# A change to a kernel

A Trainium2 kernel in raw Bass. Each change is traced through the code before it is run; then its result is given, and at the end why.

## The inputs

From the reference program:

~~~python
kernel_name = 'mk_xattn_ffn_d1_seqx_r4_ab06d1'
~~~

The reference program's inputs, by name, type and shape:

~~~text
x: float32 [4, 1024, 256]
ctx_1024: float32 [4, 64, 256]
mask_Bx1xSxS2_ik1: int32 [4, 1, 1024, 64]
L0_xattn_Wq: float32 [256, 256]
L0_xattn_bq: float32 [256]
L0_xattn_Wk: float32 [256, 16]
L0_xattn_bk: float32 [16]
L0_xattn_Wv: float32 [256, 16]
L0_xattn_bv: float32 [16]
L0_xattn_Wo: float32 [256, 256]
L0_xattn_bo: float32 [256]
L0_ffn_mix_kernel: float32 [3, 256]
L0_ffn_W1: float32 [9, 256, 64]
L0_ffn_b1: float32 [9, 64]
L0_ffn_W2: float32 [9, 64, 256]
L0_ffn_b2: float32 [9, 256]
L0_ffn_Wo1: float32 [256, 64]
L0_ffn_bo1: float32 [64]
L0_ffn_Wo2: float32 [64, 9]
L0_ffn_bo2: float32 [9]
L0_ffn_gamma: float32 [256]
L0_ffn_beta: float32 [256]
~~~

## The kernel

This version passes the check below. Parts that the changes do not touch are left out, as marked.

~~~python
from contextlib import ExitStack
import numpy as np
import concourse.bass as bass
from concourse import mybir
F32 = mybir.dt.float32
F32R = mybir.dt.float32r
BF16 = mybir.dt.bfloat16
I32 = mybir.dt.int32
ALU = mybir.AluOpType
ACT = mybir.ActivationFunctionType
AX = mybir.AxisListType
P = 128
B, S, D = 4, 1024, 256
# ... lines 14 to 16 left out
CH = 512
NJ = S // CH
NT = CH // P
KD = D // P
NPAIR = H // 2
NM = 5
EPS = 1e-5
# ... lines 24 to 62 left out
def layer_program(nc, x, ctx, mask, Wq, bq, Wk, bk, Wv, bv, Wo, bo, mixk, W1, b1, W2, b2,
                  Wo1, bo1, Wo2, bo2, gamma, beta, consts, out):
    with ExitStack() as stack:
        def sb(name, shape, dt=F32):
            return stack.enter_context(nc.sbuf_tensor(name, shape, dt))
        def sem(name):
            return stack.enter_context(nc.semaphore(name))
# ... lines 70 to 83 left out
        bos, gms, bts = sb("bos", [P, D]), sb("gms", [P, D]), sb("bts", [P, D])
# ... lines 85 to 89 left out
        halfneg = sb("halfneg", [P, NT])
# ... lines 91 to 103 left out
        ln2 = ln_buffers("2")
        ln3 = ln_buffers("3")
# ... lines 106 to 118 left out
        x1 = sb("x1", [P, NJ, NT, D])
        xh2 = sb("xh2", [P, NJ, NT, D])
# ... lines 121 to 136 left out
        x1b = sb("x1b", [P, NJ, NT, D])
        xh2f = sb("xh2f", [P, NT, D])
        y = sb("y", [P, NT, D])
        bc32 = y[:, 0, :].rearrange("p (c n) -> p c n", c=KD)
        ps = stack.enter_context(nc.psum_tensor("ps", [P, 8, CH], F32))
# ... lines 142 to 163 left out
        s_ln3s, s_ln3h, s_ln3p = sem("ln3_stats"), sem("ln3_halves"), sem("ln3_var_parts")
        s_ln3v, s_ln3r, s_ln3 = sem("ln3_var"), sem("ln3_rstd"), sem("ln3_done")
# ... lines 166 to 182 left out
        s_xmh, s_xml = sem("mixed_hi"), sem("mixed_lo")
        s_f, s_fa, s_fv = sem("ffn_slot_filled"), sem("ffn_slot_read_by_act"), sem("ffn_slot_read_by_dve")
        s_gsum, s_gmax, s_gcand, s_oh = sem("gate_sum"), sem("gate_max"), sem("gate_cand"), sem("onehot")
        s_x1b, s_yg, s_yo = sem("x1_plus_beta"), sem("times_gamma"), sem("out_ready")
# ... lines 187 to 192 stand in the diff
            return b * per_row + n
        xr = x.rearrange("b (j k p) d -> p b j k d", p=P, k=NT)
        outr = out.rearrange("b (j k p) d -> p b j k d", p=P, k=NT)
        mr = mask.rearrange("b o (j k p) s -> p (b o) j k s", p=P, k=NT)
        SPREAD_BANKS = (0, 1, 4, 5)
        def quarter(g):
            return slice(32 * g, 32 * g + 32)
        def half_rows(a):
            return slice(64 * a, 64 * a + 64)
        def banks_for_max(n, f):
# ... lines 203 to 208 stand in the diff
                self.s_f, self.s_fa, self.s_fv, self.s_hh, self.s_hl = filled, read_by_act, read_by_dve, hi_done, lo_done
            def filled(self, b, j, use):
                return self.count(b, j, NU, self.uses.index(use) + 1)
            def read_by_act(self, b, j, n):
                return self.count(b, j, NFA, n)
            def read_by_dve(self, b, j, n):
                return self.first + self.count(b, j, NFV, n)
# ... lines 216 to 221 stand in the diff
                return at(b, NJ * per, j * per + n)
            def bank(self, j, use):
                return 6 + (j * NU + self.uses.index(use)) % 2
            def h(self, m, rows=slice(0, P)):
                return hs[rows, m, :]
            def selected(self, m, r):
                return hs[0:r, m, :] if m < 4 else h4s[0:r, :]
            def hi(self, m, r):
                return hmh[0:r, m, :]
            def lo(self, m, r):
                return hml[0:r, m, :]
            def x(self, k):
                return xh2f[:, k, :]
        class BehindSteps(Usual):
# ... lines 236 to 244 stand in the diff
                return n
            def bank(self, j, use):
                return self.banks[use]
            def h(self, m, rows=slice(0, P)):
                return e[rows, m, :]
            def selected(self, m, r):
                return e[0:r, m, :] if m < 4 else e[0:r, 5, :]
            def hi(self, m, r):
                return lhh[0:r, m, :] if m < 4 else xTh[0:r, 0, :]
            def lo(self, m, r):
                return qr[0:r, m, :] if m < KD else lhl[0:r, m - KD, :] if m < 4 else xTl[0:r, 0, :]
            def x(self, k):
                return xh2[:, 1, k, :]
        usual, last = Usual(s_f, s_fa, s_fv, s_hh, s_hl), Last(s_lf, s_lfa, s_lfv, s_lhh, s_lhl)
        behind = BehindSteps(s_f, s_fa, s_fv, s_hh, s_hl)
        last_y = xin[:, 1]
        def rows_of(m):
            return P if m < 4 else DM + NPATH
        block = stack.enter_context(nc.Block())
        @block.sync
        def _(sp):
            def load(dst, src, s):
                sp.dma_start(dst, src).then_inc(s, 16)
# ... lines 268 to 279 left out
            def store(b, j):
                sp.wait_ge(s_yo, 1 + at(b, NJ, j + 1))
                sp.dma_start(outr[:, b, j], y[:, :, :]).then_inc(s_out[j], 16)
# ... lines 283 to 315 left out
            for half in range(2):
                sp.wait_ge(s_lyo, half + 1)
                h = slice(2 * half, 2 * half + 2)
                sp.dma_start(outr[:, B - 1, 1, h], last_y[:, h, :]).then_inc(s_out[1], 16)
            sp.wait_ge(s_out[0], 16 * B)
            sp.wait_ge(s_out[1], 16 + 16 * (B - 1) + 32)
        @block.tensor
        def _(pe):
# ... lines 324 to 380 left out
            def wq(b, j, bank, first_f=False):
# ... lines 382 to 386 left out
                for m in range(KD):
                    ms = slice(m * P, (m + 1) * P)
                    two_pass(ps[:, bank + m, :], (lambda k: wqh[:, k, ms], lambda k: wql[:, k, ms]), lambda k: xTh[:, k, :])
                    third_pass(ps[:, bank + m, :], lambda k: wqh[:, k, ms], lambda k: xTl[:, k, :]).then_inc(s_qp, 1)
# ... lines 391 to 442 left out
            def pv(b, j, front, f):
# ... lines 444 to 448 left out
                for half in range(2):
                    pe.wait_ge(s_e, at(b, NJ * 4, j * 4 + 2 * half + 2))
# ... lines 451 to 467 left out
            def project_out(b, j, tiles):
                pe.wait_ge(s_oT, at(b, 2 * NJ, 2 * j + tiles[0] // 2 + 1))
                for k in tiles:
                    for c in range(KD):
                        mm = nc.tensor.matmul(ps[:, k // 2, (k % 2) * D:(k % 2 + 1) * D], osb[:, c, k * P:(k + 1) * P],
                                              wo[:, c, :], start=(c == 0), stop=(c == KD - 1))
                mm.then_inc(s_wo, 1)
            def t2(b, j, bank=0):
                pe.wait_ge(s_x1, at(b, 2 * NJ, 2 * (j + 1)))
                pe.wait_ge(s_ln2, at(b, NJ, j + 1))
                for c in range(KD):
                    for k in range(NT):
                        mm = nc.tensor.transpose(ps[:, bank + c, k * P:(k + 1) * P], xh2[:, j, k, c * P:(c + 1) * P], ident)
                    mm.then_inc(s_x2p, 1)
            def take_slot(b, j, use, L):
                if L is last:
                    if use == "h4":
                        pe.wait_ge(s_x2T, at(b, NJ * KD, NJ * KD))
                        pe.wait_ge(s_oT, at(b, 2 * NJ, 2 * NJ))
                    elif use[:3] == "rep":
                        pe.wait_ge(L.s_fa, min(int(use[3]) + 2, NFA))
                    elif use == "w2a":
# ... lines 490 to 499 stand in the diff
                        if act:
                            pe.wait_ge(L.s_fa, at(b, NJ * NFA, reads))
                        else:
                            pe.wait_ge(L.s_fv, L.first + at(b, NJ * NFV, reads))
                return ps[:, L.bank(j, use), :]
            def w1(b, j, m, L=usual):
                o = take_slot(b, j, f"h{m}", L)
                js, ms = slice(j * CH, (j + 1) * CH), slice(m * P, (m + 1) * P)
# ... lines 508 to 511 left out
            def gate(b, j, L=usual):
                o = take_slot(b, j, "gate", L)
# ... lines 514 to 518 left out
            def rep(b, j, m, L=usual):
                o = take_slot(b, j, f"rep{m}", L)
                if m == 0:
                    pe.wait_ge(s_oh, at(b, NJ, j + 1))
                for k in range(NT):
                    ks = slice(k * P, (k + 1) * P)
                    for a in range(2):
                        p = 2 * m + a
                        if p < NPATH:
                            sel = oh[:, k, p:p + 1].broadcast_to([P, DM])
                            mm = nc.tensor.matmul(o[a * DM:(a + 1) * DM, ks], sel, ident_b, start=True, stop=True)
                        else:
                            mm = nc.tensor.matmul(o[DM:, ks], oh[:, k, :], ident_b,
# ... lines 532 to 540 stand in the diff
                    if terms == "hi":
                        if k == 0:
                            pe.wait_ge(L.s_hh, L.count(b, j, NM, m + 1))
                        nc.tensor.matmul(o, L.hi(m, r)[:, ks], w2h[0:r, m, :], start=(m == 0), stop=False)
                        nc.tensor.matmul(o, L.hi(m, r)[:, ks], w2l[0:r, m, :], start=False, stop=False)
                    else:
# ... lines 547 to 553 stand in the diff
                    w2_product(b, j, k, "hi", L)
                    w2_product(b, j, k, "lo", L)
            def step(n, front, f, after, late=None):
                banks = banks_for_max(n, f)
# ... lines 558 to 596 left out
                elif front:
# ... lines 598 to 607 left out
                    rep(*f, 4)
                if n:
                    project_out(*n, (2, 3))
                if f and front:
# ... lines 612 to 624 stand in the diff
            t1(0, 0, 6)
            keys()
            pe.wait_ge(s_wqh, 1)
            pe.wait_ge(s_wql, 1)
# ... lines 629 to 637 left out
            for r in range(1, B - 1):
                step((r, 0), (r, 1), (r - 1, 0), (r + 1, 0), (0, 1) if r == 1 else None)
                step((r, 1), (r + 1, 0), (r - 1, 1), (r + 1, 1))
            step((B - 1, 0), (B - 1, 1), (B - 2, 0), None)
            step((B - 1, 1), None, (B - 2, 1), None)
            f0, f1 = (B - 1, 0), (B - 1, 1)
            w1(*f0, 0, behind)
            w1(*f0, 4, behind)
# ... lines 646 to 665 left out
        def _(act):
            def load(dst, src, s):
                act.dma_start(dst, src).then_inc(s, 16)
# ... lines 669 to 687 left out
            def copies_t1(b, j, bank, first=False, mask_bank=2):
# ... lines 689 to 692 left out
                for c in range(KD):
                    act.wait_ge(s_xTp, at(b, NJ * KD, j * KD + c + 1))
                    nc.scalar.activation(xTh[:, c, :], ps[:, bank + c, :], ACT.Copy).then_inc(s_xTh, 1)
                if first:
                    mask_copy(b, j, mask_bank)
            def q_copy(b, j, bank):
# ... lines 699 to 701 left out
                for m in range(KD):
                    act.wait_ge(s_qp, at(b, NJ * KD, j * KD + m + 1))
                    nc.scalar.activation(q[:, m, :], ps[:, bank + m, :], ACT.Identity, bias=bqs[:, m:m + 1]).then_inc(s_q, 1)
# ... lines 705 to 708 left out
            def softmax_exp(b, j, half):
                act.wait_ge(s_dn, at(b, NJ, j))
                for i in (2 * half, 2 * half + 1):
                    act.wait_ge(s_st, at(b, NJ * NPAIR, j * NPAIR + 2 * i + 2))
                    bank = 2 + 2 * (i % 2)
                    nc.scalar.activation(e[:, 2 * i:2 * i + 2, :], ps[:, bank:bank + 2, :], ACT.Exp).then_inc(s_e, 1)
            def pv_copy(b, j):
                act.wait_ge(s_o, at(b, NJ, j + 1))
                act.wait_ge(s_wo, at(b, 2 * NJ, 2 * j))
                nc.scalar.activation(osb[:, :, :], ps[:, 0:2, :], ACT.Copy).then_inc(s_osb, 1)
            def copy_t2(b, j, bank=0):
                act.wait_ge(s_xm, at(b, NJ * KD, 0))
                for c in range(KD):
                    act.wait_ge(s_x2p, at(b, NJ * KD, j * KD + c + 1))
                    nc.scalar.activation(x2T[:, c, 1 + j * CH:1 + (j + 1) * CH], ps[:, bank + c, :], ACT.Copy).then_inc(s_x2T, 1)
            def layernorm1_apply(b, j):
                act.wait_ge(s_xTp, at(b, NJ * KD, j * KD))
                act.wait_ge(s_ln1b, at(b, NJ, j + 1))
                for k in range(NT // 2 if (b, j) == (0, 0) else NT):
                    a = nc.scalar.activation(xh1[:, k, :], xin[:, j, k, :], ACT.Identity,
                                             bias=ln1[5][:, k:k + 1], scale=ln1[7][:, k:k + 1])
                a.then_inc(s_ln1, 1)
            def layernorm2_apply(b, j):
                act.wait_ge(s_ln2b, at(b, NJ, j + 1))
                for k in range(NT):
                    a = nc.scalar.activation(xh2[:, j, k, :], x1[:, j, k, :], ACT.Identity,
                                             bias=ln2[5][:, k:k + 1], scale=ln2[7][:, k:k + 1])
# ... lines 736 to 744 left out
            def hidden(b, j, m, L=usual):
                act.wait_ge(L.s_f, L.filled(b, j, f"h{m}"))
                bank = L.bank(j, f"h{m}")
                if L is not last and m == 0:
                    act.wait_ge(s_hl, 1 + at(b, NJ * NM, j * NM))
                if m == 4:
                    if L is last:
                        act.wait_ge(s_dn, at(b, NJ, NJ))
                        act.wait_ge(s_f, usual.filled(b, 0, "gate"))
                    nc.scalar.activation(L.h(4, slice(0, DM)), ps[0:DM, bank, :], ACT.Identity, bias=b1s[0:DM, 4:5])
                    nc.scalar.activation(thT[DM:, :], ps[DM:, bank, :], ACT.Tanh, bias=b1s[DM:, 4:5]).then_inc(L.s_fa, 1)
                else:
                    nc.scalar.activation(L.h(m), ps[:, bank, :], ACT.Identity, bias=b1s[:, m:m + 1]).then_inc(L.s_fa, 1)
            def keep_xh2(b, j):
                act.wait_ge(s_yg, 1 + at(b, NJ, j))
                nc.scalar.activation(xh2f[:, :, :], xh2[:, j], ACT.Copy).then_inc(s_xh2f, 1)
            def selected_hi(b, j, m, L=usual):
                act.wait_ge(L.s_fv, L.read_by_dve(b, j, m + 2))
                r = rows_of(m)
                nc.scalar.activation(L.hi(m, r), L.selected(m, r), ACT.Copy).then_inc(L.s_hh, 1)
# ... lines 765 to 831 left out
            step((B - 1, 0), (B - 1, 1), (B - 2, 0), None)
            step((B - 1, 1), None, (B - 2, 1), None)
            f0, f1 = (B - 1, 0), (B - 1, 1)
            hidden(*f0, 0, behind)
            hidden(*f0, 4, behind)
            hidden(*f0, 1, behind)
            mixed_hi(*f1)
            hidden(*f0, 2, behind)
            hidden(*f0, 3, behind)
            keep_xh2(*f0)
            selected_hi(*f0, 0, behind)
            hidden(*f1, 4, last)
            selected_hi(*f0, 1, behind)
            hidden(*f1, 0, last)
            selected_hi(*f0, 2, behind)
            hidden(*f1, 1, last)
            selected_hi(*f0, 3, behind)
            selected_hi(*f0, 4, behind)
            hidden(*f1, 2, last)
# ... lines 851 to 856 stand in the diff
            def memsets():
                v.memset(x2T[:, :, 0:1], 0.0).then_inc(s_fv, 1)
                v.memset(x2T[:, :, S + 1:S + 2], 0.0)
                v.memset(oh[:, :, :], 0.0)
            def transposed_context_copied():
                dve.wait_ge(s_setup_pe, 1)
                for a in range(2):
                    ins = v.tensor_copy(ctxT[:, :, :, a, :], ps[:, 3, :].rearrange("p (c b s) -> p c b s", c=KD, b=B))
# ... lines 865 to 869 left out
            def keys():
                dve.wait_ge(s_setup_pe, 2)
                v.tensor_scalar(krep[:, :, :], ps[:, 4, 0:B * SK].rearrange("p (b s) -> p b s", b=B), bks[:, 0:1],
                                float(DK) ** -0.5, ALU.add, ALU.mult).then_inc(s_setup_v, 1)
            def values():
                dve.wait_ge(s_setup_pe, 3)
                v.tensor_tensor(vall[:, :, :], ps[:, 1, 0:B * DK].rearrange("p (b d) -> p b d", b=B),
                                bvs[:, :].rearrange("p (b d) -> p b d", b=1).broadcast_to([P, B, DK]),
                                ALU.add).then_inc(s_setup_v, 1)
            def wq_lo():
                dve.wait_ge(s_wqh, 1)
                v.tensor_tensor(wql[:, :, :], wq32, wqh[:, :, :].bitcast(F32), ALU.subtract).then_inc(s_wql, 1)
            def first_layernorm1_upper():
                dve.wait_ge(s_ln1b, 1)
                for k in range(NT // 2, NT):
                    a = v.tensor_scalar(xh1[:, k, :], xin[:, 0, k, :], ln1[7][:, k:k + 1], ln1[5][:, k:k + 1], ALU.mult, ALU.add)
                a.then_inc(s_ln1d, 1)
            def layernorm2_apply(b, j):
                dve.wait_ge(s_ln2b, at(b, NJ, j + 1))
                for k in range(NT):
                    a = v.tensor_scalar(xh2[:, j, k, :], x1[:, j, k, :], ln2[7][:, k:k + 1], ln2[5][:, k:k + 1], ALU.mult, ALU.add)
                a.then_inc(s_ln2, 1)
            def ffn_weights_lo():
                dve.wait_ge(s_w1h, 1)
                v.tensor_tensor(w1l[:, :, :], w1_32, w1h[:, :, :].bitcast(F32), ALU.subtract).then_inc(s_w1l, 1)
                dve.wait_ge(s_w2h, 1)
                v.tensor_tensor(w2l[:, 0:4, :], w2_32[:, 0:4, :], w2h[:, 0:4, :].bitcast(F32), ALU.subtract)
                r = DM + NPATH
                v.tensor_tensor(w2l[0:r, 4, :], w2_32[0:r, 4, :], w2h[0:r, 4, :].bitcast(F32),
# ... lines 899 to 942 stand in the diff
                c = at(b, NJ, j + 1)
                dve.wait_ge(s_x[j], at(b, 16, 16))
                stats(lambda k: xin[:, j, k, :], ln1, (s_ln1s, s_ln1h, s_ln1p, s_ln1v), c, -1.0)
                dve.wait_ge(s_m[j], at(b, 16, 16))
                dve.wait_ge(s_mTp, at(b, NJ, j))
                v.tensor_scalar(mb[:, :, :, :], min_[:, j].rearrange("p k (a s) -> p k a s", a=1).broadcast_to([P, NT, 2, SK]),
                                0, MASKED, ALU.is_equal, ALU.mult).then_inc(s_mb, 1)
            def x_lo(b, j, bank):
                dve.wait_ge(s_qp, at(b, NJ * KD, j * KD))
                for c in range(KD):
                    dve.wait_ge(s_xTh, at(b, NJ * KD, j * KD + c + 1))
                    a = v.tensor_tensor(xTl[:, c, :], ps[:, bank + c, :], xTh[:, c, :].bitcast(F32), ALU.subtract)
# ... lines 955 to 966 left out
            def split_max(b, j):
# ... lines 968 to 971 left out
                v.tensor_tensor(nm[:, :, :, H:2 * H], maxima, nm[:, :, :, 0:H], ALU.subtract).then_inc(s_nm, 1)
            def invert(b, j):
                dve.wait_ge(s_dn, at(b, NJ, j + 1))
                v.reciprocal(rD[:, :], ps[:, 2, 0:P]).then_inc(s_inv, 1)
# ... lines 976 to 979 left out
                v.scalar_tensor_tensor(out=rDs[:, :], in0=rDs[:, :].bitcast(F32), scalar=cst[:, C_LO:C_LO + 1], in1=rD[:, :],
                                       op0=ALU.mult, op1=ALU.add).then_inc(s_rd, 1)
            def attn_normalise(b, j):
                dve.wait_ge(s_bc, at(b, NJ, j + 1))
                dve.wait_ge(s_osb, at(b, NJ, j + 1))
                for half in range(2):
                    h, banks = slice(2 * half * P, 2 * (half + 1) * P), slice(SPREAD_BANKS[2 * half], SPREAD_BANKS[2 * half] + 2)
                    o = osb[:, :, h].rearrange("p c (k t) -> p k c t", k=2)
                    v.tensor_tensor(o, o, ps[:, banks, 0:KD * P].rearrange("p k (c t) -> p k c t", c=KD),
                                    ALU.mult).then_inc(s_oT, 1)
            def x1_stats(b, j, half):
# ... lines 991 to 993 left out
                dve.wait_ge(s_wo, at(b, 2 * NJ, 2 * j + half + 1))
                v.tensor_tensor(x1[:, j, h, :], ps[:, half, :].rearrange("p (k d) -> p k d", d=D), x1[:, j, h, :],
                                ALU.add).then_inc(s_x1, 1)
                dve.wait_ge(s_x1, at(b, 2 * NJ, 2 * j + half + 1))
                row_stats(lambda k: x1[:, j, k, :], ln2, (2 * half, 2 * half + 1)).then_inc(s_ln2s, 1)
                if half:
                    variance(ln2, (s_ln2s, s_ln2h, s_ln2p, s_ln2v), c, 2 * c, -1.0)
            def mix(b, j, last, sems):
                dve.wait_ge(s_x2T, at(b, NJ * KD, (j + 1) * KD))
                for c in range(KD):
# ... lines 1004 to 1010 left out
                    v.tensor_scalar(xm[:, c, m], x2T[:, c, t:t + last], mks[:, 0, c:c + 1], None, ALU.mult).then_inc(sems[0], 1)
                    dve.wait_ge(sems[0], n)
                    v.scalar_tensor_tensor(out=xm[:, c, m], in0=x2T[:, c, t + 1:t + 1 + last], scalar=mks[:, 1, c:c + 1],
                                           in1=xm[:, c, m], op0=ALU.mult, op1=ALU.add).then_inc(sems[1], 1)
                    dve.wait_ge(sems[1], n)
                    v.scalar_tensor_tensor(out=xm[:, c, m], in0=x2T[:, c, t + 2:t + 2 + last], scalar=mks[:, 2, c:c + 1],
                                           in1=xm[:, c, m], op0=ALU.mult, op1=ALU.add).then_inc(sems[2], 1)
# ... lines 1018 to 1021 left out
            def last_column(b):
                col = slice(CH - 1, CH)
                dve.wait_ge(s_x2T, at(b, NJ * KD, NJ * KD))
                v.tensor_tensor(edge[:, :, :], x2T[:, :, CH - 1:CH + 2], mks[:, :, :].rearrange("p t c -> p c t"),
                                ALU.mult).then_inc(s_edge, 1)
                dve.wait_ge(s_edge, b + 1)
                v.tensor_reduce(xm[:, :, col], edge[:, :, :], AX.X, ALU.add).then_inc(s_xm, KD)
                dve.wait_ge(s_xm, at(b, NJ * KD, KD))
                dve.wait_ge(s_earlyl, at(b, KD, KD))
                v.tensor_copy(xmh[:, :, col], xm[:, :, col]).then_inc(s_xmh, KD)
                dve.wait_ge(s_xmh, at(b, NJ * KD, KD))
                v.tensor_tensor(xml[:, :, col], xm[:, :, col], xmh[:, :, col].bitcast(F32), ALU.subtract).then_inc(s_xml, KD)
            def mixed_lo(b, j):
                for c in range(KD):
                    dve.wait_ge(s_xmh, at(b, NJ * KD, j * KD + c + 1))
                    js = slice(j * CH, (j + 1) * CH)
                    v.tensor_tensor(xml[:, c, js], xm[:, c, :], xmh[:, c, js].bitcast(F32), ALU.subtract).then_inc(s_xml, 1)
            def argmax(b, j, L=usual):
                bank = L.bank(j, "gate")
                c = at(b, NJ, j + 1)
                dve.wait_ge(L.s_f, L.filled(b, j, "gate"))
                scores, found = [ps[:, bank, i * NT * NPATH:(i + 1) * NT * NPATH].rearrange("p (k n) -> p k n", n=NPATH)
                                 for i in range(2)]
                v.tensor_tensor(scores, scores, bo2s[:, :].rearrange("p (k n) -> p k n", k=1).broadcast_to([P, NT, NPATH]),
                                ALU.add).then_inc(s_gsum, 1)
                dve.wait_ge(s_gsum, c)
                v.tensor_reduce(gmax[:, :], scores, AX.X, ALU.max).then_inc(s_gmax, 1)
                dve.wait_ge(s_gmax, c)
                iota = cst[:, C_IO:C_IO + NPATH].rearrange("p (k n) -> p k n", k=1).broadcast_to([P, NT, NPATH])
                def per_tile(t):
                    return t[:, :].rearrange("p (k n) -> p k n", n=1).broadcast_to([P, NT, NPATH])
                v.tensor_tensor(found, scores, per_tile(gmax), ALU.is_ge).then_inc(s_gcand, 1)
                dve.wait_ge(s_gcand, at(b, 2 * NJ, 2 * j + 1))
                v.tensor_tensor(found, found, iota, ALU.mult).then_inc(s_gcand, 1)
                dve.wait_ge(s_gcand, at(b, 2 * NJ, 2 * j + 2))
                v.tensor_reduce(gidx[:, :], found, AX.X, ALU.min).then_inc(L.s_fv, 1)
                dve.wait_ge(L.s_fv, L.read_by_dve(b, j, 1))
                v.tensor_tensor(oh[:, :, 0:NPATH], iota, per_tile(gidx), ALU.is_equal).then_inc(s_oh, 1)
            def select(b, j, m, L=usual):
                dve.wait_ge(L.s_fa, L.read_by_act(b, j, min(m + 2, NFA)))
                dve.wait_ge(L.s_f, L.filled(b, j, f"rep{m}"))
# ... lines 1063 to 1087 stand in the diff
            def step(n, front, f, after, late=None):
                banks = banks_for_max(n, f)
                if after:
                    layernorm1_stats(*after)
                if n and n == (0, 0):
                    ffn_weights_lo()
                if late and f:
                    last_column(late[0])
                elif late:
# ... lines 1097 to 1106 left out
                if f:
                    argmax(*f)
# ... lines 1109 to 1118 left out
                if f:
# ... lines 1120 to 1124 left out
                    select(*f, 3)
                    select(*f, 4)
# ... lines 1127 to 1138 left out
                        split_max(*front)
                    if n:
                        x1_stats(*n, 0)
                        x1_stats(*n, 1)
# ... lines 1143 to 1160 stand in the diff
            first_layernorm1_upper()
            memsets()
            key_weights_repeated()
            wq_lo()
# ... lines 1165 to 1169 left out
            for r in range(1, B - 1):
                step((r, 0), (r, 1), (r - 1, 0), (r + 1, 0), (0, 1) if r == 1 else None)
                step((r, 1), (r + 1, 0), (r - 1, 1), (r + 1, 1))
# ... lines 1173 to 1212 stand in the diff
            g.memset(halfneg[:, :], -0.5).then_inc(s_init, 1)
            g.memset(spare[:, 0:1], 0.0).then_inc(s_yg, 1)
            g.memset(spare[:, 1:2], 0.0).then_inc(s_yo, 1)
            g.memset(spare[:, 2:3], 0.0).then_inc(s_out[1], 16)
            g.memset(spare[:, 3:4], 0.0).then_inc(s_hl, 1)
            def operands(b):
                pool.wait_ge(s_st, at(b, NJ * NPAIR, 0))
                g.tensor_tensor(kmx[:, :].rearrange("p (h s) -> p h s", h=4), krep[:, bass.ds(b, 1), :].broadcast_to([P, 4, SK]),
                                cst[:, C_D4:C_D4 + 4 * SK].rearrange("p (h s) -> p h s", h=4), ALU.mult).then_inc(s_km, 1)
                g.tensor_tensor(kst[:, :].rearrange("p (h s) -> p h s", h=2), krep[:, bass.ds(b, 1), :].broadcast_to([P, 2, SK]),
                                cst[:, C_D2:C_D2 + 2 * SK].rearrange("p (h s) -> p h s", h=2), ALU.mult).then_inc(s_km, 1)
            def value_operand(b):
# ... lines 1225 to 1227 left out
                g.tensor_tensor(vd[:, :].rearrange("p (h d) -> p h d", h=2), vall[:, bass.ds(b, 1), :].broadcast_to([P, 2, DK]),
                                cst[:, C_VM:C_VM + 32].rearrange("p (h d) -> p h d", h=2), ALU.mult).then_inc(s_km, 1)
            def rstd(ln, s_v, s_r, c):
                pool.wait_ge(s_v, c)
                g.tensor_tensor(ln[7][:, :], ln[6][:, :], halfneg[:, :], ALU.pow).then_inc(s_r, 1)
            def rstd1(b, j):
# ... lines 1234 to 1236 left out
                g.tensor_tensor(ln1[5][:, :], ln1[3][:, :], ln1[7][:, :], ALU.mult).then_inc(s_ln1b, 1)
            def rstd2(b, j):
# ... lines 1239 to 1241 left out
                g.tensor_tensor(ln2[5][:, :], ln2[3][:, :], ln2[7][:, :], ALU.mult).then_inc(s_ln2b, 1)
            def add_bo(b, j, f):
                if f:
                    pool.wait_ge(s_x1b, at(f[0], NJ, f[1] + 1))
# ... lines 1246 to 1249 left out
            def add_beta(b, j):
                pool.wait_ge(s_yo, at(b, NJ, j))
                for k in range(NT):
                    a = g.tensor_tensor(x1b[:, j, k], x1[:, j, k], bts[:, :], ALU.add)
                a.then_inc(s_x1b, 1)
            def mixed_lo(b, j):
                for c in range(KD):
                    pool.wait_ge(s_xmh, at(b, NJ * KD, j * KD + c + 1))
                    js = slice(j * CH, (j + 1) * CH)
                    g.tensor_tensor(xml[:, c, js], xm[:, c, :], xmh[:, c, js].bitcast(F32), ALU.subtract).then_inc(s_xml, 1)
            def early_mixed_lo(b):
                for c in range(KD):
                    pool.wait_ge(s_earlyh, at(b, KD, c + 1))
                    js = slice(0, CH - 1)
                    g.tensor_tensor(xml[:, c, js], xm[:, c, js], xmh[:, c, js].bitcast(F32), ALU.subtract).then_inc(s_earlyl, 1)
            def finish(b, j):
                c = at(b, NJ, j + 1)
                pool.wait_ge(s_ln3, c)
                pool.wait_ge(s_out[1 - j], at(b, 16, 16))
                for k in range(NT):
                    a = g.tensor_tensor(y[:, k], xh2f[:, k], gms[:, :], ALU.mult)
                a.then_inc(s_yg, 1)
                pool.wait_ge(s_yg, 1 + c)
                pool.wait_ge(s_x1b, c)
# ... lines 1274 to 1283 stand in the diff
                if after:
                    rstd1(*after)
                if f and f[1] == 0:
                    mixed_lo(f[0], 1)
# ... lines 1288 to 1301 left out
                if f:
                    for m in range(NM):
                        selected_lo(*f, m)
                if n:
                    rstd2(*n)
                if f:
                    rstd(ln3, s_ln3v, s_ln3r, at(f[0], NJ, f[1] + 1))
                if f:
                    finish(*f)
# ... lines 1311 to 1320 left out
            for r in range(1, B - 1):
                step((r, 0), (r, 1), (r - 1, 0), (r + 1, 0), (r - 1, 1))
                step((r, 1), (r + 1, 0), (r - 1, 1), (r + 1, 1), (r, 0))
# ... lines 1324 to 1335 stand in the diff
_ATTN = ["Wq", "bq", "Wk", "bk", "Wv", "bv", "Wo", "bo"]
_FFN = ["mix_kernel", "W1", "b1", "W2", "b2", "Wo1", "bo1", "Wo2", "bo2", "gamma", "beta"]
def kernel(**inputs):
# ... lines 1339 to 1346 left out
    out = nc.dram_tensor("out_0", (B, S, D), F32, kind="ExternalOutput").ap()
# ... lines 1348 to 1350 left out
~~~

## The check

Each version is built for the chip and then run in the instruction-level simulator with its race detector on. The run must end, and the outputs must be finite and agree with the reference within bounds. A version can fail by a data race, a semaphore race, a deadlock, NaN or inf, wrong values, a read of memory that it has not written, or a refusal by the build. The simulator fills memory that was never written with NaN and refuses most reads of bytes that still belong to an earlier tile. The race detector takes semaphore waits and drains, with what follows from them, as order. Queue order serves between TensorE's matmuls and transposes, except in the row-tile case below; on another engine it does not order a compute instruction's write after an earlier compute instruction's read, whatever the distance. It also counts as data races, when nothing orders them, two engines on one PSUM bank and 32-partition quadrant, reads included; two matmuls from different row tiles of one tiling mode into one bank and quadrant; and two Pool instructions in which different Q7 cores both read or both write the same 16 partitions, the cores being counted from each operand's start partition. A wait on an engine's compute instruction covers its earlier compute instructions. Most reads of SBUF or PSUM bytes last written under another tensor's name are refused, padding included.

## Change 1, to the kernel above

~~~diff
--- before.py
+++ after.py
@@ -187,6 +187,7 @@
         s_lf, s_lfa, s_lfv = sem("last_ffn_filled"), sem("last_ffn_read_by_act"), sem("last_ffn_read_by_dve")
         s_lhh, s_lhl, s_lones = sem("last_selected_hi"), sem("last_selected_lo"), sem("last_b2_selector_ones")
         s_lyg, s_lx1b, s_lyo = sem("last_times_gamma"), sem("last_x1_plus_beta"), sem("last_out_ready")
+        s_tb, s_tn, s_tg = sem("tail_bias"), sem("tail_normalised"), sem("tail_times_gamma")
         s_xh2f, s_hh, s_hl = sem("xh2_kept"), sem("selected_hi"), sem("selected_lo")
         s_out = [sem(f"out_stored{j}") for j in range(NJ)]
         def at(b, per_row, n):
@@ -203,6 +204,10 @@
             return (6, 2) if n and not f else (2, 4)
         def row_broadcast(vec, n, parts=P):
             return vec.rearrange("(o n) -> o n", o=1).broadcast_to([parts, n])
+        HALVES = ((0, 1), (2, 3))
+        LAST_GROUPS = ((0, 1), (2,), (3,))
+        BEFORE_TAIL = NJ * (B - 1)
+        TAIL_LN = (ln3, ln2)
         NFA, NFV, NU = NM, NM + 3, 2 * NM + 3
         class Path:
             def __init__(self, filled, read_by_act, read_by_dve, hi_done, lo_done):
@@ -216,6 +221,7 @@
         class Usual(Path):
             uses = ["h0", "h4", "h1", "gate", "rep0", "h2", "h3", "rep1", "rep2", "rep3", "rep4", "w2a", "w2b"]
             by_act = [u in ("h4", "h0", "h1", "h2", "h3") for u in uses]
+            w2 = HALVES
             first = 1
             tanh = 2
             def count(self, b, j, per, n):
@@ -236,9 +242,10 @@
             uses = ["h0", "h4", "h1", "gate", "h2", "h3", "rep0", "rep1", "rep2", "rep3", "rep4", "w2a", "w2b"]
             by_act = [u in ("h4", "h0", "h1", "h2", "h3") for u in uses]
         class Last(Path):
-            uses = ["h4", "h0", "h1", "gate", "h2", "h3", "rep0", "rep1", "rep2", "rep3", "rep4", "w2a", "w2b"]
+            uses = ["h4", "h0", "h1", "gate", "h2", "h3", "rep0", "rep1", "rep2", "rep3", "rep4", "w2a", "w2b", "w2c"]
             banks = {"h4": 4, "h0": 0, "h1": 1, "h2": 2, "h3": 3, "gate": 5, "rep0": 0, "rep1": 1, "rep2": 2, "rep3": 3,
-                     "rep4": 4, "w2a": 5, "w2b": 0}
+                     "rep4": 4, "w2a": 5, "w2b": 0, "w2c": 1}
+            w2 = LAST_GROUPS
             first = 0
             tanh = 1
             def count(self, b, j, per, n):
@@ -490,10 +497,12 @@
                         pe.wait_ge(L.s_fv, 1)
                     elif use == "w2b":
                         pe.wait_ge(L.s_fv, 2)
+                    elif use == "w2c":
+                        pe.wait_ge(L.s_fv, 3)
                 else:
                     before = j * NU + L.uses.index(use) - 2
                     if before < 0:
-                        pe.wait_ge(L.s_fv, L.read_by_dve(b, 0, 0))
+                        pe.wait_ge(L.s_fv, L.read_by_dve(b, 0, before + 1))
                     else:
                         act = L.by_act[before % NU]
                         reads = sum(L.by_act[i % NU] == act for i in range(before + 1))
@@ -532,9 +541,11 @@
                                                   start=True, stop=True)
                 mm.then_inc(L.s_f, 1)
             def w2_product(b, j, k, terms, L=usual):
-                if k % 2 == 0 and terms == "hi":
-                    take_slot(b, j, ("w2a", "w2b")[k // 2], L)
-                o = ps[:, L.bank(j, ("w2a", "w2b")[k // 2]), (k % 2) * D:(k % 2 + 1) * D]
+                group = [k in tiles for tiles in L.w2].index(True)
+                use, i = ("w2a", "w2b", "w2c")[group], L.w2[group].index(k)
+                if i == 0 and terms == "hi":
+                    take_slot(b, j, use, L)
+                o = ps[:, L.bank(j, use), i * D:(i + 1) * D]
                 ks = slice(k * P, (k + 1) * P)
                 for m in range(NM):
                     r = rows_of(m)
@@ -547,7 +558,7 @@
                         if k == 0:
                             pe.wait_ge(L.s_hl, L.first + L.count(b, j, NM, m + 1))
                         mm = nc.tensor.matmul(o, L.lo(m, r)[:, ks], w2h[0:r, m, :], start=False, stop=(m == NM - 1))
-                if k % 2 == 1 and terms == "lo":
+                if k == L.w2[group][-1] and terms == "lo":
                     mm.then_inc(L.s_f, 1)
             def w2_tiles(b, j, tiles, L=usual):
                 for k in tiles:
@@ -612,13 +623,15 @@
                     scores_for_max(*front, 3, banks)
                 if f:
                     w2_tiles(*f, (0, 1))
-                    w2_tiles(*f, (2, 3))
+                    w2_tiles(*f, (2, 3) if front else (2,))
                 if front:
                     negmax_transposed(*front, 3 if f else 6 if n else 0, n)
                 if after and n and not f:
                     t1(*after, 6)
                 if f:
                     t2(*n)
+                if f and not front:
+                    w2_tiles(*f, (3,))
                 if after and f:
                     t1(*after, 0)
             context_transposed()
@@ -851,6 +864,12 @@
             hidden(*f1, 3, last)
             for m in range(NM):
                 selected_hi(*f1, m, last)
+            for i, half in enumerate(HALVES):
+                act.wait_ge(s_tb, i + 1)
+                for k in half:
+                    a = nc.scalar.activation(xh2f[:, k, :], xh2f[:, k, :], ACT.Identity,
+                                             bias=ln3[5][:, k:k + 1], scale=ln3[7][:, k:k + 1])
+                a.then_inc(s_tn, 1)
         @block.vector
         def _(dve):
             v = nc.vector
@@ -899,44 +918,43 @@
                                 ALU.subtract).then_inc(s_w2l, 1)
                 dve.wait_ge(s_w2l, 1)
                 v.memset(hs[DM:, 4, :], 1.0).then_inc(s_ones, 1)
-            def last_finish(b, j):
-                c = at(b, NJ, j + 1)
-                dve.wait_ge(s_ln3v, c)
-                for k in range(NT):
-                    a = v.scalar_tensor_tensor(out=last_y[:, k, :], in0=last.x(k), scalar=ln3[3][:, k:k + 1], in1=gms[:, :],
+            def times_gamma(dst, x, i):
+                dve.wait_ge(s_ln3v, BEFORE_TAIL + i + 1)
+                for k in HALVES[i % 2]:
+                    a = v.scalar_tensor_tensor(out=dst[:, k, :], in0=x(k), scalar=TAIL_LN[i // 2][3][:, k:k + 1], in1=gms[:, :],
                                                op0=ALU.subtract, op1=ALU.mult)
                 a.then_inc(s_lyg, 1)
-                dve.wait_ge(s_lyg, 1)
-                dve.wait_ge(s_lx1b, 1)
-                dve.wait_ge(s_ln3r, c)
-                for k in range(NT):
-                    a = v.scalar_tensor_tensor(out=last_y[:, k, :], in0=last_y[:, k, :], scalar=ln3[7][:, k:k + 1],
-                                               in1=x1[:, j, k, :], op0=ALU.mult, op1=ALU.add)
-                    if k % 2 == 1:
-                        a.then_inc(s_lyo, 1)
+            def plus_x1(dst, x1_beta, i):
+                dve.wait_ge(s_lyg, i - 1)
+                dve.wait_ge(s_ln3r, BEFORE_TAIL + i + 1)
+                for k in HALVES[i % 2]:
+                    a = v.scalar_tensor_tensor(out=dst[:, k, :], in0=dst[:, k, :], scalar=TAIL_LN[i // 2][7][:, k:k + 1],
+                                               in1=x1_beta[:, k, :], op0=ALU.mult, op1=ALU.add)
+                return a
             def row_stats(src, ln, tiles):
                 for k in tiles:
                     a = v.bn_stats(ln[0][:, k].rearrange("p a c -> p (a c)"), src(k))
                 return a
-            def variance(ln, sems, count, stats_count, sign=1.0):
-                st, su, dm, mu, va, vb, ve, _ = ln
+            def variance(ln, sems, count, stats_count, sign=1.0, tiles=range(NT)):
+                t = slice(tiles[0], tiles[-1] + 1)
+                st = ln[0][:, t]
+                su, dm, mu, va, vb, ve = [buffer[:, t] for buffer in ln[1:7]]
                 s_stats, s_halves, s_parts, s_var = sems
                 dve.wait_ge(s_stats, stats_count)
-                v.tensor_tensor(su[:, :, :], st[:, :, 0, :], st[:, :, 1, :], ALU.add)
-                v.tensor_tensor(dm[:, :], st[:, :, 0, 1], st[:, :, 1, 1], ALU.subtract).then_inc(s_halves, 1)
+                v.tensor_tensor(su, st[:, :, 0, :], st[:, :, 1, :], ALU.add)
+                v.tensor_tensor(dm, st[:, :, 0, 1], st[:, :, 1, 1], ALU.subtract).then_inc(s_halves, 1)
                 dve.wait_ge(s_halves, count)
-                v.tensor_scalar(mu[:, :], su[:, :, 1], 0.5 * sign, None, ALU.mult)
-                v.tensor_scalar(va[:, :], su[:, :, 2], 1.0 / D, EPS, ALU.mult, ALU.add)
-                v.scalar_tensor_tensor(out=vb[:, :], in0=dm[:, :], scalar=0.25, in1=dm[:, :],
-                                       op0=ALU.mult, op1=ALU.mult).then_inc(s_parts, 1)
+                v.tensor_scalar(mu, su[:, :, 1], 0.5 * sign, None, ALU.mult)
+                v.tensor_scalar(va, su[:, :, 2], 1.0 / D, EPS, ALU.mult, ALU.add)
+                v.scalar_tensor_tensor(out=vb, in0=dm, scalar=0.25, in1=dm, op0=ALU.mult, op1=ALU.mult).then_inc(s_parts, 1)
                 dve.wait_ge(s_parts, count)
-                v.tensor_tensor(ve[:, :], va[:, :], vb[:, :], ALU.add).then_inc(s_var, 1)
+                v.tensor_tensor(ve, va, vb, ALU.add).then_inc(s_var, 1)
             def stats(src, ln, sems, count, sign=1.0):
                 row_stats(src, ln, range(NT)).then_inc(sems[0], 1)
                 variance(ln, sems, count, count, sign)
-            def normalise(dst, src, ln, s_r, s_done, count):
+            def normalise(dst, src, ln, s_r, s_done, count, tiles=range(NT)):
                 dve.wait_ge(s_r, count)
-                for k in range(NT):
+                for k in tiles:
                     a = v.tensor_scalar(dst(k), src(k), ln[3][:, k:k + 1], ln[7][:, k:k + 1], ALU.subtract, ALU.mult)
                 a.then_inc(s_done, 1)
             def layernorm1_stats(b, j):
@@ -1063,25 +1081,26 @@
                 r = rows_of(m)
                 v.tensor_tensor(L.selected(m, r), L.h(m, slice(0, r)), ps[0:r, L.bank(j, f"rep{m}"), :],
                                 ALU.mult).then_inc(L.s_fv, 1)
-            def selected_lo(b, j, m, L=usual):
-                dve.wait_ge(L.s_hh, L.count(b, j, NM, m + 1))
-                r = rows_of(m)
-                v.tensor_tensor(L.lo(m, r), L.selected(m, r), L.hi(m, r).bitcast(F32), ALU.subtract).then_inc(L.s_hl, 1)
-            def residual(b, j, half, L=usual):
+            def residual(b, j, group, L=usual):
                 c = at(b, NJ, j + 1)
-                if half == 0 and L is not last:
+                if group == 0 and L is not last:
                     dve.wait_ge(s_xh2f, c)
-                use = ("w2a", "w2b")[half]
+                use, tiles = ("w2a", "w2b", "w2c")[group], L.w2[group]
                 dve.wait_ge(L.s_f, L.filled(b, j, use))
-                k = 2 * half
-                x = xh2f[:, k:k + 2, :] if L is not last else xh2[:, 1, k:k + 2, :]
-                v.tensor_tensor(x, x, ps[:, L.bank(j, use), :].rearrange("p (k d) -> p k d", d=D), ALU.add).then_inc(L.s_fv, 1)
-            def residual_stats(b, j, half, L=usual):
-                c, k = at(b, NJ, j + 1), 2 * half
-                dve.wait_ge(L.s_fv, L.read_by_dve(b, j, NFV - 1 + half))
-                row_stats(L.x, ln3, (k, k + 1)).then_inc(s_ln3s, 1)
+                k, n = tiles[0], len(tiles)
+                x = xh2f[:, k:k + n, :] if L is not last else xh2[:, 1, k:k + n, :]
+                v.tensor_tensor(x, x, ps[:, L.bank(j, use), 0:n * D].rearrange("p (k d) -> p k d", d=D),
+                                ALU.add).then_inc(L.s_fv, 1)
+            def residual_row_stats(b, j, group, L=usual):
+                dve.wait_ge(L.s_fv, L.read_by_dve(b, j, NFV - 1 + group))
+                row_stats(L.x, TAIL_LN[L is last], L.w2[group]).then_inc(s_ln3s, 1)
+            def residual_stats(b, j, half):
+                c = at(b, NJ, j + 1)
+                residual_row_stats(b, j, half)
                 if half:
                     variance(ln3, (s_ln3s, s_ln3h, s_ln3p, s_ln3v), c, 2 * c)
+            def tail_variance(i, stats, sign=1.0):
+                variance(TAIL_LN[i // 2], (s_ln3s, s_ln3h, s_ln3p, s_ln3v), BEFORE_TAIL + i + 1, 2 * BEFORE_TAIL + stats, sign, HALVES[i % 2])
             def layernorm3_apply(b, j):
                 c = at(b, NJ, j + 1)
                 normalise(lambda k: xh2f[:, k, :], lambda k: xh2f[:, k, :], ln3, s_ln3r, s_ln3, c)
@@ -1143,18 +1162,20 @@
                 if f:
                     residual(*f, 0)
                     residual_stats(*f, 0)
+                if f and not front:
+                    last_column(n[0])
+                if f:
                     residual(*f, 1)
-                if f:
                     residual_stats(*f, 1)
-                if f and n[1] == NJ - 1:
+                if f and front and n[1] == NJ - 1:
                     last_column(n[0])
                 if n and not front:
                     second_mix(n[0])
                 if after and n:
                     x_lo(*after, 0 if f else 6)
-                if f:
+                if f and front:
                     layernorm3_apply(*f)
-                elif n:
+                elif n and front:
                     layernorm2_apply(*n)
             layernorm1_stats(0, 0)
             transposed_context_copied()
@@ -1173,40 +1194,33 @@
             step((B - 1, 0), (B - 1, 1), (B - 2, 0), None)
             step((B - 1, 1), None, (B - 2, 1), None)
             f0, f1 = (B - 1, 0), (B - 1, 1)
+            argmax(*f0, behind)
+            layernorm3_apply(B - 2, 1)
+            mixed_lo(*f1)
+            for m in range(NM):
+                select(*f0, m, behind)
             v.memset(e[DM:, 4, :], 1.0).then_inc(s_lones, 1)
+            argmax(*f1, last)
             dve.wait_ge(s_lones, 1)
-            argmax(*f0, behind)
-            mixed_lo(*f1)
-            select(*f0, 0, behind)
-            select(*f0, 1, behind)
-            selected_lo(*f0, 0, behind)
-            select(*f0, 2, behind)
-            selected_lo(*f0, 1, behind)
-            select(*f0, 3, behind)
-            selected_lo(*f0, 2, behind)
-            select(*f0, 4, behind)
-            selected_lo(*f0, 3, behind)
-            selected_lo(*f0, 4, behind)
-            argmax(*f1, last)
-            select(*f1, 0, last)
-            select(*f1, 1, last)
-            selected_lo(*f1, 0, last)
-            select(*f1, 2, last)
-            selected_lo(*f1, 1, last)
-            select(*f1, 3, last)
-            selected_lo(*f1, 2, last)
-            select(*f1, 4, last)
-            selected_lo(*f1, 3, last)
-            residual(*f0, 0, behind)
-            selected_lo(*f1, 4, last)
-            residual_stats(*f0, 0, behind)
-            residual(*f0, 1, behind)
-            residual_stats(*f0, 1, behind)
-            layernorm3_apply(*f0)
+            for m in range(NM):
+                select(*f1, m, last)
             for half in range(2):
-                residual(*f1, half, last)
-                residual_stats(*f1, half, last)
-            last_finish(B - 1, 1)
+                residual(*f0, half, behind)
+                residual_row_stats(*f0, half, behind)
+                tail_variance(half, half + 1, -1.0)
+            residual(*f1, 0, last)
+            residual_row_stats(*f1, 0, last)
+            tail_variance(2, 3)
+            residual(*f1, 1, last)
+            residual_row_stats(*f1, 1, last)
+            times_gamma(last_y, last.x, 2)
+            residual(*f1, 2, last)
+            residual_row_stats(*f1, 2, last)
+            tail_variance(3, 5)
+            dve.wait_ge(s_lx1b, 1)
+            plus_x1(last_y, x1[:, 1], 2).then_inc(s_lyo, 1)
+            times_gamma(last_y, last.x, 3)
+            plus_x1(last_y, x1[:, 1], 3).then_inc(s_lyo, 1)
         @block.gpsimd
         def _(pool):
             g = nc.gpsimd
@@ -1274,10 +1288,30 @@
                 for k in range(NT):
                     a = g.tensor_tensor(y[:, k], y[:, k], x1b[:, j, k], ALU.add)
                 a.then_inc(s_yo, 1)
-            def selected_lo(b, j, m):
-                pool.wait_ge(s_hh, usual.count(b, j, NM, m + 1))
+            def tail_rstd(i):
+                t = slice(HALVES[i % 2][0], HALVES[i % 2][-1] + 1)
+                pool.wait_ge(s_ln3v, BEFORE_TAIL + i + 1)
+                g.tensor_tensor(TAIL_LN[i // 2][7][:, t], TAIL_LN[i // 2][6][:, t], halfneg[:, t], ALU.pow).then_inc(s_ln3r, 1)
+            def tail_bias(i):
+                t = slice(HALVES[i][0], HALVES[i][-1] + 1)
+                pool.wait_ge(s_ln3r, BEFORE_TAIL + i + 1)
+                g.tensor_tensor(ln3[5][:, t], ln3[3][:, t], ln3[7][:, t], ALU.mult).then_inc(s_tb, 1)
+            def tail_gamma(i):
+                pool.wait_ge(s_tn, i + 1)
+                pool.wait_ge(s_out[1], at(B - 1, 16, 16))
+                for k in HALVES[i]:
+                    a = g.tensor_tensor(y[:, k], xh2f[:, k], gms[:, :], ALU.mult)
+                a.then_inc(s_tg, 1)
+            def tail_add(i):
+                pool.wait_ge(s_tg, i + 1)
+                pool.wait_ge(s_x1b, at(B - 1, NJ, 1))
+                for k in HALVES[i]:
+                    a = g.tensor_tensor(y[:, k], y[:, k], x1b[:, 0, k], ALU.add)
+                return a
+            def selected_lo(b, j, m, L=usual):
+                pool.wait_ge(L.s_hh, L.count(b, j, NM, m + 1))
                 r = rows_of(m)
-                g.tensor_tensor(usual.lo(m, r), usual.selected(m, r), usual.hi(m, r).bitcast(F32), ALU.subtract).then_inc(s_hl, 1)
+                g.tensor_tensor(L.lo(m, r), L.selected(m, r), L.hi(m, r).bitcast(F32), ALU.subtract).then_inc(L.s_hl, 1)
             def step(n, front, f, after, next_f):
                 if front and front[1] == 0:
                     operands(front[0])
@@ -1324,12 +1358,23 @@
             step((B - 1, 0), (B - 1, 1), (B - 2, 0), None, (B - 2, 1))
             step((B - 1, 1), None, (B - 2, 1), None, (B - 1, 0))
             f0, f1 = (B - 1, 0), (B - 1, 1)
+            for m in range(NM):
+                selected_lo(*f0, m)
             for k in range(NT):
                 a = g.tensor_tensor(x1[:, 1, k], x1[:, 1, k], bts[:, :], ALU.add)
             a.then_inc(s_lx1b, 1)
-            rstd(ln3, s_ln3v, s_ln3r, at(B - 1, NJ, 1))
-            finish(*f0)
-            rstd(ln3, s_ln3v, s_ln3r, at(B - 1, NJ, 2))
+            for m in range(NM):
+                selected_lo(*f1, m, last)
+            tail_rstd(0)
+            tail_bias(0)
+            tail_gamma(0)
+            tail_rstd(1)
+            tail_bias(1)
+            tail_add(0)
+            tail_gamma(1)
+            tail_rstd(2)
+            tail_add(1).then_inc(s_yo, 1)
+            tail_rstd(3)
 WK_LOADS = 4
 WF_LOADS = KD + 1 + 4 + 3 + 4
 _PREFIX = ("L0_xattn_", "L0_ffn_")
~~~

### Trace

1. Hunks in order.
   - 187: adds `s_tb`, `s_tn`, `s_tg`.
   - 203: adds `HALVES`, `LAST_GROUPS`, `BEFORE_TAIL` = 2*3 = 6, `TAIL_LN = (ln3, ln2)`.
   - 216, 236: `w2` groups; `Last` gains "w2c" in bank 1.
   - 490: a wait for w2c, and a looser wait for the first two slots.
   - 532, 547: `w2_product` by group.
   - 612: the last step's `w2_tiles` split around `t2`.
   - 851: an ACT tail on `xh2f`.
   - 899: `times_gamma`, `plus_x1`, sliced `variance`.
   - 1063: DVE `selected_lo` removed; residual by group.
   - 1143: `last_column` earlier and LN3 out of the last step.
   - 1173: the DVE tail reordered.
   - 1274, 1324: a Pool tail in place of `finish(*f0)`.

2. Slot wait `read_by_dve(b, 0, before + 1)`. For `h0`, `before` = -2, so n = -1; for `h4`, n = 0. The preceding chunk has j = 1: w2a has index 11, bank 6 + 24 % 2 = 6, and w2b has bank 7. `h0` at j = 0 goes into bank 6, `h4` into 7. DVE reads per chunk number NFV = 8 (gate, five reps, w2a, w2b), so n = -1 is exactly the w2a read. At b = 0 the wait becomes 0 instead of 1. The lost increment is the `x2T` memset, which reads no PSUM, and PE reads no `x2T`. Nothing is lost.

3. Last's banks. w2b (tile 2, bank 0) waits `s_lfv` 2, w2c (tile 3, bank 1) waits 3. `s_lfv` goes: argmax 1, select 0 → 2, select 1 → 3. `select(1)` reads rep1 in bank 1, so value 3 frees it. w2a waits 1, the `gidx` reduce, the last read of bank 5. While DVE reads bank 0 for `residual(*f1, 1, last)`, PE writes bank 1: distinct banks. Fill counts: w2c index 13, so 14; fills come from k = 1, 2, 3 at "lo". The PE tail calls at 646 to 665 are left out; any order by rising k gives these counts. Stats waits `NFV - 1 + group` are 7, 8, 9, matching the residual increments after 6.

4. Could the split of `w2_tiles` in the last step lock up? PE: tiles 0, 1, 2, then `t2(3,1)`, then tile 3. `t2` needs `s_x1` and `s_ln2`. DVE has issued `x1_stats(*n, 1)` before `residual(*f, 0)`, and Pool runs `rstd2(*n)` before `rstd(ln3...)`. DVE then runs `residual` 0, `last_column`, `residual` 1. `last_column` needs `s_x2T` 16 from ACT after `t2`, and `s_earlyl` from Pool. Pool's printed tail of the step is contiguous from `selected_lo` to `finish`. `finish` waits on `s_ln3`, which formerly also followed `last_column`; so the early product cannot lie behind `finish`. It therefore precedes `rstd`, and no cycle closes. ACT's body of the step is left out. Tile 3 uses bank 7, `t2` banks 0 and 1. Tile 2's accumulation is complete when tile 3's start clears bank 7's bits, which by the Trainium skill's PSUM page leaves the data alone.

5. Data under the moved `last_column`: it writes column 511 of `xm`, `xmh`, `xml`. The running chunk (2,1) uses columns 512 to 1023 of `xmh` and `xml`. The `xm` column keeps its `s_earlyl` wait before the split. `second_mix` still follows it.

6. `layernorm3_apply(2,1)` now follows `argmax(*f0, behind)`. Does that argmax need Pool's `finish(2,1)`? It needs h0, h4, h1 and the gate. `hidden(*f0, 0, behind)` waits `s_hl` 31 = 1 + 30, supplied by Pool's `selected_lo(2,1)` before `finish`. ACT's `keep_xh2` waits `s_yg` 7 = 1 + 6, after that `finish`, and stands after `hidden(*f0, 3)`. Argmax does not depend on it, so progress continues. The bare `elif n and front` skips both LN3 and LN2 in that step, as intended: with `f` set, DVE never applied LN2 there.

7. Pool `selected_lo(*f0, m)` writes `hml` with `usual` waits; `behind` shares `s_hh` and `s_hl`. PE's earlier reads of `hml` ended before the w2b residual, LN3 and `finish(2,1)`, all before Pool goes on. For `last`, Pool waits `s_lhh`, ACT increments it after DVE's select, and `s_lhl` reaches PE with `first` = 0. All operands are in SBUF, legal for Pool. DVE's removed `s_hh` waits guarded only those subtracts.

8. `argmax(*f1, last)` rewrites `oh`, which PE reads for f0's reps. All five `select(*f0, m)` precede it, and `select` 4 waits for rep4's fill, so PE has finished reading. `e[DM:, 4]` is set to one before argmax, and `s_lones` is waited before `select(*f1, 4, last)` reads it.

9. Statistics counts. Twelve increments of `s_ln3s` precede the tail. f0 gives 13 and 14; `tail_variance(0, 1)` waits 13, `(1, 2)` 14. f1 gives 15, 16, 17; `tail_variance(2, 3)` waits 15, `(3, 5)` 17. `s_ln3v`, `s_ln3h` and `s_ln3p` go 7, 8, 9, 10 against `BEFORE_TAIL + i + 1`. Slices: `su` becomes [P,2,3], `su[:, :, 1]` [P,2]; shapes agree.

10. Same-engine write after read: `variance` for i = 0 overwrites `ln3[3]`, read by `layernorm3_apply(2,1)` on DVE. Queue order would not do, but `dve.wait_ge(s_gsum, c)` inside `argmax(*f1, last)` waits on a later DVE instruction and covers those reads. `ln2[3]` and `ln2[7]`: Pool's and ACT's reads for (3,1) precede `s_ln2`, `t2` and ACT's `x2T` copies; DVE waited for `s_x2T` in `last_column`. Pool's write of `ln2[7]` waits `s_ln3v` 9, inheriting that.

11. f0's tail. With sign -1, `ln3[3]` = -mean, `ln3[5]` = -mean*rstd, and ACT computes x*rstd - mean*rstd: right. `ln3[5]` is also `vb`; Pool writes columns 0:2 after `s_ln3v` 7, hence after `ve` has read them, while `variance(1)` touches 2:4. ACT waits `s_tb`, a later Pool instruction than the rstd write. In-place `xh2f` follows the stats through the same chain.

12. `y`: `tail_gamma` waits `s_out[1]` 64 = 16 + 48, the store of (2,1). `tail_add` waits `s_tg` 1, then 2, and `s_x1b` 7. Only `tail_add(1)` increments `s_yo`, to 1 + 6 + 1 = 8, the value `store(3,0)` waits for; that wait covers the earlier Pool add of tiles 0 and 1.

13. f1's tail: sign +1, (x - mean)*gamma, then times rstd plus x1 + beta. `plus_x1` waits `s_lyg` 1 then 2 and `s_ln3r` 9 then 10. `tail_rstd(2)` stands behind `tail_gamma(1)`, which waits for ACT's `s_tn` 2; ACT gets there after `selected_hi(*f1)`, with no need of DVE's `plus_x1`. `s_lyo` 1 and 2 release the two stores. `s_lx1b` is waited before x1 is read.

14. The riskiest new access is the reuse of `ln2` for f1's statistics, closed by DVE's `s_x2T` wait and Pool's `s_ln3v` wait. Next is tile 3 in bank 1, closed by `pe.wait_ge(L.s_fv, 3)`. No fault appears on the printed lines; the left-out PE tail and step bodies leave some doubt. Forecast: it passes.

Verdict before the run: it passes the check (chance of passing: 83 in 100).

### Result

The version passed the check. It also gave the right result on a Trainium2 chip.

## Why change 1 passed

A near version failed with a data race:

~~~text
RaceCondition: Single-core race (core 0)
WRITE(mu3) without proper synchronization with prior op READ(mu3) which is Pool instruction #229, but this WRITE is only synchronized with Pool instructions through #227.
Prior Instruction I-5088 :  PL TensorTensor wait:S[ln3_rstd]>=7 out=[dt.float32@vb3_set:[[4, 128], [1, 2]]] in=[dt.float32@mu3_set:[[4, 128], [1, 2]], dt.float32@rs3_set:[[4, 128], [1, 2]]] op=AluOpType.mult  update:S[tail_bias]++1
[cut]
~~~

From that version to this one (the hunks that bear on the fault; 4 others are left out):

~~~diff
--- before.py
+++ after.py
@@ -208,4 +208,5 @@
         LAST_GROUPS = ((0, 1), (2,), (3,))
         BEFORE_TAIL = NJ * (B - 1)
+        TAIL_LN = (ln3, ln2)
         NFA, NFV, NU = NM, NM + 3, 2 * NM + 3
         class Path:
@@ -1100,5 +1101,5 @@
                     variance(ln3, (s_ln3s, s_ln3h, s_ln3p, s_ln3v), c, 2 * c)
             def tail_variance(i, stats, sign=1.0):
-                variance(ln3, (s_ln3s, s_ln3h, s_ln3p, s_ln3v), BEFORE_TAIL + i + 1, 2 * BEFORE_TAIL + stats, sign, HALVES[i % 2])
+                variance(TAIL_LN[i // 2], (s_ln3s, s_ln3h, s_ln3p, s_ln3v), BEFORE_TAIL + i + 1, 2 * BEFORE_TAIL + stats, sign, HALVES[i % 2])
             def layernorm3_apply(b, j):
                 c = at(b, NJ, j + 1)
~~~

The easiest place to break is the start of f1's statistics. `tail_variance(2, 3)` writes its mean for tiles 0 and 1 while Pool may still be in f0's `tail_bias(0)`, which reads `ln3[3][:, t]` for the same tiles. Between the two, DVE waits on nothing that Pool increments after that read. `residual(*f1, 0, last)` depends only on the W2 product, so on Pool's earlier `selected_lo`.

Here `TAIL_LN = (ln3, ln2)` and `variance(TAIL_LN[i // 2], ...)` send i = 2 and 3 to `ln2`, so f0's mean stays untouched.

The near version passed `ln3` there. Its message names Pool #229: it waits `ln3_rstd` >= 7 (6 + 0 + 1) and multiplies two columns of `mu3_set` and `rs3_set` into `vb3_set`, which is `tail_bias(0)`. The write is the mean of `tail_variance(2, 3)`: the write for i = 0 comes before that read, and i = 1 and 3 touch columns 2 and 3 only. "Only synchronized ... through #227" fits a last known Pool instruction that is a `selected_lo`, with `tail_rstd(0)` between (likely).

The rule, from the check's terms and the message, is that a cross-engine write after a read needs a wait. Reusing `ln2` is safe because its readers for (3,1) finish before `s_x2T`, which DVE waits in `last_column`.

The trace in hindsight. Step 1 is loose in one detail: the changed slot wait is looser for the first slot only, since for `h4` `before + 1` is 0, the old argument. Steps 10 and 14 decided it: they picked the reuse of `ln2` as the riskiest access and closed it with the `s_x2T` wait. What the trace lacks is the reason for the second set: no step asks whether `tail_variance(2, 3)` could overwrite the mean that `tail_bias(0)` reads. Step 11 compares Pool's columns with `variance(1)` only; the switch to `ln2` closes the matter unsaid.

The recounts hold: `s_ln3s` 13 to 17, `s_ln3v` 7 to 10, `s_yo` 8, `s_out[1]` 64, fill 14.

Step 3 (order of the PE tail), step 4 (place of the early product, ACT's body) and step 10 (who applies LN2 in the last step) leaned on left-out lines. The pass settles the lock-up and ordering doubts for the check, and the chip gave the right result.

To carry over. When a tail hands part of one chunk's statistics to another engine, check whether the next chunk's statistics overwrite the same columns before that engine's read is waited for; if separate buffers are used instead, check that their earlier readers are done.
